# A change to a kernel

A Trainium2 kernel in raw Bass. Each change is traced through the code before it is run; then its result is given, and at the end why.

## The inputs

From the reference program:

~~~python
kernel_name = 'mk_perceiver_d1_seqx_r4_e4efa0'
~~~

The reference program's inputs, by name, type and shape:

~~~text
x: float32 [8, 64, 256]
ctx_1024: float32 [8, 1024, 256]
L0_xattn_Wq: float32 [256, 1024]
L0_xattn_Wkv: float32 [256, 2048]
L0_xattn_Wo: float32 [1024, 256]
L0_xattn_ln1_w: float32 [256]
L0_xattn_ln1_b: float32 [256]
L0_xattn_ln2_w: float32 [256]
L0_xattn_ln2_b: float32 [256]
L0_attn_norm_w: float32 [256]
L0_attn_norm_b: float32 [256]
L0_attn_W_in: float32 [256, 1024]
L0_attn_conv_w: float32 [512, 4]
L0_attn_conv_b: float32 [512]
L0_attn_x_proj_w: float32 [512, 33]
L0_attn_dt_w: float32 [512]
L0_attn_dt_b: float32 [512]
L0_attn_A_log: float32 [512, 16]
L0_attn_D: float32 [512]
L0_attn_W_out: float32 [512, 256]
L0_ffn_combine_weights: float32 [2048, 8]
L0_ffn_top_idx: int32 [512, 8]
L0_ffn_W1: float32 [8, 256, 1024]
L0_ffn_b1: float32 [8, 1024]
L0_ffn_W2: float32 [8, 1024, 256]
L0_ffn_b2: float32 [8, 256]
~~~

## The kernel

This version passes the check below. Parts that the changes do not touch are left out, as marked.

~~~python
from contextlib import ExitStack
import concourse.bass as bass
from concourse import mybir
F32 = mybir.dt.float32
F32R = mybir.dt.float32r
BF16 = mybir.dt.bfloat16
I32 = mybir.dt.int32
ALU = mybir.AluOpType
ACT = mybir.ActivationFunctionType
X = mybir.AxisListType.X
XY = mybir.AxisListType.XY
ds = bass.ds
P = 128
EPS = 1e-5
def perceiver_kernel(nc, x, ctx_in, Wq, Wkv, Wo, ln1_w, ln1_b, ln2_w, ln2_b,
                     norm_w, norm_b, W_in, conv_w, conv_b, x_proj_w, dt_w, dt_b, A_log, D_skip, W_out,
                     combine_w, top_idx, W1, b1, W2, b2, out):
    B, L, C = x.shape
    S = ctx_in.shape[1]
    INNER = Wq.shape[1]
    DH = 64
    HP = INNER // (2 * DH)
    CK = C // P
    SJ = S // P
    T = B * L
    TT = T // P
    BP = P // L
    DI = conv_w.shape[0]
    DT = DI // P
    TAPS = conv_w.shape[1]
    NS = A_log.shape[1]
    NX = x_proj_w.shape[1]
    E, _, FF = W1.shape
    FT = FF // P
    SC = top_idx.shape[0] // P
    RING = 4
    EG = E // RING
    ROUNDS = T // P
    SCALE = float(DH) ** -0.5
    GT = 4
    MISC = 8
    assert HP == MISC and C == 2 * P and P == 2 * L and SJ == 8 and TT * P == T == 512
    top = ExitStack()
    with top:
        def sem(name):
            return top.enter_context(nc.semaphore(name))
        def sb(stack, name, shape, dt=F32):
            return stack.enter_context(nc.sbuf_tensor(name, shape, dt))
        def row(v):
            return v.rearrange("(a d) -> a d", a=1)
        ident = sb(top, "ident", [P, P])
        x1 = sb(top, "x1", [P, TT, C])
        q_t = sb(top, "q_t", [P, HP, T])
        psum = top.enter_context(nc.psum_tensor("psum", [P, 8, 512], F32))
# ... lines 55 to 109 left out
        def part(*shape):
            size = 1
            for n in shape:
                size *= n
            view = room[:, used[0]:used[0] + size]
            used[0] += size
            return view.rearrange("p (a b) -> p a b", b=shape[-1])
        win = part(CK, 2 * DI)
        wout = part(DT, C)
        NR = 64 + NX
        wxp = part(DT, NR)
        convw = part(DT, TAPS)
        dvec = part(4, DT)
# ... lines 123 to 129 left out
        onehot = sb(lists, "onehot", [P, SC * E, P], BF16)
# ... lines 131 to 135 left out
        onetile = sb(mam, "onetile", [P, SC * E, TT], BF16)
        place_f = sb(mam, "place_f", [P, SC * E])
        tile_f = sb(mam, "tile_f", [P, SC * E])
        iota_i = sb(mam, "iota_i", [P, P], I32)
        iota_f = sb(mam, "iota_f", [P, P])
        before = sb(mam, "before", [P, P], BF16)
# ... lines 142 to 148 left out
        coef_hl = sb(mam, "coef_hl", [P, TT, E, 2], F32R)
        b1_rows = sb(mam, "b1_rows", [E * FT, P])
        b1_t = sb(mam, "b1_t", [P, E * FT])
        mres = sb(mam, "mres", [P, TT, C])
        conv = sb(mam, "conv", [P, DT, T])
# ... lines 154 to 167 left out
        front.close()
        w1, w2 = [sb(mam, "w1_0", [P, CK, FF])], [sb(mam, "w2_0", [P, FT, C])]
        sb(mam, "rest_of_front", [P, DT * B * (L + TAPS - 1) + TT * C + CK * T - CK * FF - FT * C])
        steps = ExitStack()
        dec = [sb(steps, f"dec{i}", [P, DT, T]) for i in range(2)]
        drive = [sb(steps, f"drive{i}", [P, DT, T]) for i in range(2)]
        steps.close()
        for i in (1, 2):
            w1.append(sb(mam, f"w1_{i}", [P, CK, FF]))
            w2.append(sb(mam, f"w2_{i}", [P, FT, C]))
        res = ExitStack()
        state = [sb(res, f"state{i}", [P, DT, T]) for i in range(2)]
        read = [sb(res, f"read{i}", [P, DT, T]) for i in range(2)]
        res.close()
        w1.append(sb(mam, "w1_3", [P, CK, FF]))
        w2.append(sb(mam, "w2_3", [P, FT, C]))
        xg_t = sb(mam, "xg_t", [P, CK, E, P])
        hid = sb(mam, "hid", [P, FT, P])
        sb(mam, "rest_of_res", [P, FT, P])
        oper = ExitStack()
        dts = sb(oper, "dts", [P, DT, T])
        dtx = sb(oper, "dtx", [P, DT, T])
        xc = sb(oper, "xc", [P, DT, T])
        zs = sb(oper, "zs", [P, DT, T])
        oper.close()
        coef_slot = sb(mam, "coef_slot", [P, E])
# ... lines 194 to 201 left out
        fmv = sb(mam, "fmv", [P, TT, 2])
        fvar = sb(mam, "fvar", [P, TT])
        frstd = sb(mam, "frstd", [P, TT])
        fhalf = sb(mam, "fhalf", [P, TT])
        mam.close()
        TWO = psum[:, 0:2, :]
        CUT = 364
        LG_A, LG_B = psum[:, 0:2, 0:CUT], psum[:, 2, 0:S + L - 2 * CUT]
        TP, PV, OC, MB = [psum[:, 3, :], psum[:, 4, :]], psum[:, 5, 0:C], psum[:, 6, :], psum[:, 7, :]
        XB = (0, 1, 3, 4)
        GB = (0, 6)
        ld_xlat, ld_vec, ld_wq, ld_wk, ld_wvo, ld_ctx = (sem(n) for n in (
            "ld_xlat", "ld_vec", "ld_wq", "ld_wk", "ld_wvo", "ld_ctx"))
        ld_vec2 = sem("ld_vec2")
        ld_mam, ld_idx, ld_comb, ld_b2, ld_out = (sem(n) for n in ("ld_mam", "ld_idx", "ld_comb", "ld_b2", "ld_out"))
        ld_e = [sem(f"ld_e{i}") for i in range(RING)]
        s_dve, s_pool, s_act, s_pe = sem("s_dve"), sem("s_pool"), sem("s_act"), sem("s_pe")
        s_apart, s_psc, s_lcur, m_rs, f_rs = (sem(n) for n in ("s_apart", "s_psc", "s_lcur", "m_rs", "f_rs"))
        s_id, s_pstat, s_pln, s_platt, s_pevac, s_pq, s_pqe, s_pwk, s_pwke, s_plo = (sem(n) for n in (
            "s_id", "s_pstat", "s_pln", "s_platt", "s_pevac", "s_pq", "s_pqe", "s_pwk", "s_pwke", "s_plo"))
        s_cst, s_cmv, s_cvar, s_crs, s_cnm, s_csh, s_cz, s_cw, s_cn, s_khi, s_klo, s_qcur = (sem(n) for n in (
            "s_cst", "s_cmv", "s_cvar", "s_crs", "s_cnm", "s_csh", "s_cz", "s_cw", "s_cn", "s_khi", "s_klo",
            "s_qcur"))
        s_misc, s_mhi, s_mlo = sem("s_misc"), sem("s_mhi"), sem("s_mlo")
        (s_lg, s_mx, s_nb, s_exp, s_tA, s_tB, s_tC, s_hA, s_hB, s_hC, s_lA, s_lB, s_lC,
         s_rd, s_pv, s_y, s_yt, s_yte, s_o, s_oe) = (sem("s_" + n) for n in (
             "lg mx nb exp tA tB tC hA hB hC lA lB lC rd pv y yt yte o oe").split())
        s_own = sem("s_own")
        s_den = sem("s_den")
        s_wo, s_woe = sem("s_wo"), sem("s_woe")
        (m_stat, m_ln, m_xt, m_xte, m_pad, m_xz, m_xze, m_tap, m_conv, m_xc, m_dbc, m_dhi, m_dlo, m_dt0, m_dtu, m_dta,
         m_dts, m_dtx, m_sel, m_aneg, m_b, m_bs, m_c, m_dec, m_z0, m_drv0, m_drv, m_scan, m_rd, m_acc, m_y, m_yo,
         m_x1m, m_res, m_out) = (sem("m_" + n) for n in (
             "stat ln xt xte pad xz xze tap conv xc dbc dhi dlo dt0 dtu dta dts dtx sel aneg b bs c dec z0 drv0 drv "
             "scan rd acc y yo x1m res out").split())
        r_idx, r_tab, r_oh, r_cnt, r_val, r_pre, r_pos, r_b1, r_b1e = (sem("r_" + n) for n in (
            "idx tab oh cnt val pre pos b1 b1e").split())
        (f_bn, f_stat, f_ln, f_hi_done, f_lo_done, f_hl, f_ct, f_cte, f_pick, f_turn, f_turned, f_cs, f_cse, f_gat, f_gate,
         f_h, f_he, f_o, f_os, f_oh, f_ol, f_sc, f_sce, f_b2, f_b2e, f_shift, f_all, f_fin, f_done) = (sem("f_" + n) for n in (
             "bn stat ln hi lo hl ct cte pick turn turned cs cse gat gate h he o os oh ol sc sce b2 b2e shift all fin done").split())
        def count(b, hp):
            return HP * b + hp + 1
        def back(b, slot, hp, n):
            if hp >= n:
                return b, slot, hp - n
            if isinstance(b, int) and b == 0:
                return None
            return b - 1, 1 - slot, hp - n + HP
        def apart(eng):
            eng.sem_inc(s_apart, 1)
        def misc_count(b, m):
            return MISC * b + m + 1
        def misc_dst(slot, m, hi):
            if m < 4:
                k, a = m // 2, m % 2
                return (qk_hi if hi else qk_lo)[slot][:, k, a * HP // 2:(a + 1) * HP // 2]\
                    .rearrange("p h a l -> p (h a l)")
            h, k = m % 4 // 2, m % 2
            return (kvt_hi if hi else kvt_lo)[slot][:, k, h * 512:(h + 1) * 512]
        first_groups = list(zip(list(range(4, MISC)) + list(range(4)), (7, 2, 0, 1, 3, 4, 5, 6)))
        def half(slot):
            return slice(slot * L, (slot + 1) * L)
        def all_steps(loops, body, drain):
            body(0, 0, True, None)
            with loops.Fori(0, B // 2 - 1) as p:
                body(2 * p + 1, 1, True, None)
                body(2 * p + 2, 0, True, p)
            body(B - 1, 1, False, None)
            drain(B, 0, B // 2 - 1)
        def further_rounds(eng, do_round):
            eng.wait_ge(r_pos, 2)
            longest = eng.value_load(most_i[0:1, 0:1], min_val=0, max_val=T)
            with eng.If(longest > P):
                with eng.Fori(1, ROUNDS) as r:
                    do_round(r)
        block = top.enter_context(nc.Block())
        @block.sync
        def _(sp):
# ... lines 280 to 304 left out
            with nc.allow_non_contiguous_dma(reason="four short vectors"):
                for i, v in enumerate((conv_b, dt_w, dt_b, D_skip)):
                    sp.dma_start(dvec[:, i, :], v.rearrange("(k p) -> p k", p=P)).then_inc(ld_mam, 16)
            sp.dma_start(a_neg[:], A_log.rearrange("(k p) n -> p k n", p=P)).then_inc(ld_mam, 16)
            with nc.allow_non_contiguous_dma(reason="two short vectors"):
# ... lines 310 to 314 left out
            def load_expert(e, i):
                sp.dma_start(w1[i][:], W1[ds(e, 1)].rearrange("a (k p) n -> p (a k) n", p=P)).then_inc(ld_e[i], 16)
                sp.dma_start(w2[i][:], W2[ds(e, 1)].rearrange("a (k p) n -> p (a k) n", p=P)).then_inc(ld_e[i], 16)
            sp.wait_ge(s_woe, B // 2)
            sp.dma_start(comb[:], combine_w[0:T, :].rearrange("(t p) e -> p t e", p=P)).then_inc(ld_comb, 16)
            sp.dma_start(b1_rows[:], b1.rearrange("e (f p) -> (e f) p", p=P)).then_inc(ld_comb, 16)
            sp.wait_ge(r_cnt, 1)
            sp.dma_start(b2_sb[:], b2).then_inc(ld_b2, 16)
            sp.wait_ge(m_conv, DT)
            sp.wait_ge(m_xz, 2 * DT)
            load_expert(0, 0)
            sp.wait_ge(m_scan, NS)
# ... lines 327 to 333 left out
            def more_loads(r):
                for e in range(E):
                    sp.wait_ge(f_o, E * r + e - RING + 1)
                    load_expert(e, e % RING)
# ... lines 338 to 343 left out
        def _(pool):
            done = [0]
            def link(ins):
                done[0] += 1
                ins.then_inc(s_pool, 1)
                pool.wait_ge(s_pool, done[0])
# ... lines 350 to 359 left out
            def queries(b):
                pool.wait_ge(s_misc, MISC * (b - 1) + 4)
                apart(pool)
                pool.wait_ge(s_lcur, 3 * b)
                apart(pool)
                for h in range(2):
                    rows = slice(h * DH, (h + 1) * DH)
                    pool.tensor_copy(q_cur[rows, :, h, :], q_t[rows, :, ds(b * L, L)]).then_inc(s_qcur, 1)
                    pool.wait_ge(s_qcur, 2 * b + h + 1)
            def latents(b, slot):
                rows = half(slot)
                flat = x_lat[:].rearrange("p t c -> p (t c)")
                pool.wait_ge(s_klo, b + 1)
                apart(pool)
                pool.tensor_copy(lat_cur[rows], flat[rows, ds((b - slot) * (C // BP), C)]).then_inc(s_lcur, 1)
                pool.wait_ge(s_lcur, 3 * b + 1)
                apart(pool)
                pool.tensor_scalar(cur_hi[rows], lat_cur[rows], 1.0, 0.0, ALU.mult, ALU.add).then_inc(s_lcur, 1)
                pool.wait_ge(s_lcur, 3 * b + 2)
                pool.tensor_tensor(cur_lo[rows], lat_cur[rows], cur_hi[rows].bitcast(F32), ALU.subtract)\
                    .then_inc(s_lcur, 1)
# ... lines 381 to 412 left out
            def body(b, slot, more, pair):
                if more:
                    queries(b + 1)
                    context(b + 1, 1 - slot)
                    latents(b + 1, 1 - slot)
                    pool.wait_ge(s_lcur, 3 * (b + 2))
# ... lines 419 to 423 left out
            pool.memset(xpad[:, :, :, 0:TAPS - 1], 0.0).then_inc(m_pad, 1)
            pool.tensor_tensor(pair_r[:], ident[0:NR, 0:NX], ident[0:NR, 64:NR], ALU.add).then_inc(m_sel, 1)
            pool.wait_ge(m_stat, 1)
            link(pool.tensor_scalar(tvar2[:], tmv[:, :, 1], 1.0 + EPS, EPS * EPS, ALU.mult, ALU.add))
# ... lines 428 to 440 left out
            for n in range(NS):
# ... lines 442 to 451 left out
                pool.memset(dec[i][:].rearrange("p a (b l) -> p (a b) l", l=L)[:, :, 0:1], 0.0).then_inc(m_z0, 1)
            pool.wait_ge(m_res, 1)
            pool.tensor_tensor(x1[:], x1[:], mres[:], ALU.add).then_inc(m_x1m, 1)
            pool.wait_ge(m_out, TT)
            link(pool.memset(fhalf[:], -0.5))
            pool.wait_ge(f_stat, 1)
# ... lines 458 to 460 left out
        def _(dve):
            done = [0]
            def link(ins):
                done[0] += 1
                ins.then_inc(s_dve, 1)
                dve.wait_ge(s_dve, done[0])
            def stats(src, st, mv, j_n):
                for j in range(j_n):
                    last = dve.bn_stats(st[:, j, :], src[:, j, :])
                link(last)
                for j in range(j_n):
                    last = dve.bn_aggr(mv[:, j, :], st[:, j, :])
                return last
            def ctx_stats(b, part):
                if part == 0:
                    dve.wait_ge(ld_ctx, 16 * (b + 1))
                for j in range(part * SJ // 2, (part + 1) * SJ // 2):
                    last = dve.bn_stats(cstat[:, j, :], ctx_nat[:, j, :])
                if part == 1:
                    last.then_inc(s_cst, 1)
                    dve.wait_ge(s_cst, b + 1)
                    apart(dve)
                    for j in range(SJ):
                        last = dve.bn_aggr(cmv[:, j, :], cstat[:, j, :])
                    last.then_inc(s_cmv, 1)
            def misc_lo(b, slot, m, turn=None, where=MB):
                dve.wait_ge(s_mhi, misc_count(b, m if turn is None else turn))
                dve.tensor_tensor(misc_dst(slot, m, False), where,
                                  misc_dst(slot, m, True).bitcast(F32), ALU.subtract).then_inc(s_mlo, 1)
            def ctx_scale(b):
                dve.wait_ge(s_csh, b + 1)
                for j in range(SJ):
                    last = dve.tensor_scalar(ctx_nat[:, j, :], ctx_nat[:, j, :], crstd[:, j:j + 1],
                                             cshift[:, j:j + 1], ALU.mult, ALU.add)
                last.then_inc(s_cz, 1)
# ... lines 496 to 513 left out
            def tail_lo(part, now):
                b, slot, hp = now
                u = hp % 2
                high, low, where, t0, t1 = {"A": (s_hA, s_lA, TP[0], 0, 4), "B": (s_hB, s_lB, TP[1], 4, 8),
                                            "C": (s_hC, s_lC, TP[0], 8, 9)}[part]
                dve.wait_ge(high, count(b, hp))
                rows = slice(0, P) if part != "C" else half(slot)
                dve.tensor_tensor(pt_lo[u][rows, t0:t1, :],
                                  where[rows, 0:(t1 - t0) * P].rearrange("p (t m) -> p t m", m=P),
                                  pt_hi[u][rows, t0:t1, :].bitcast(F32), ALU.subtract).then_inc(low, 1)
# ... lines 524 to 557 left out
            def body(b, slot, more, pair):
                for hp in range(HP):
                    step(b, slot, hp, True, more, pair)
            def drain(b, slot, pair):
                step(b, slot, 0, False, False, pair)
                for hp in (1, 2, 3):
                    p3 = back(b, slot, hp, 3)
                    if p3[0] is not b:
                        dve.wait_ge(s_yt, count(p3[0], p3[2]))
                        dve.tensor_copy(y_t[:], OC[:, 0:C].rearrange("p (k m) -> p k m", k=CK)).then_inc(s_yte, 1)
                    if hp == 3:
                        dve.wait_ge(s_wo, pair + 1)
                        dve.tensor_tensor(x1[:, ds(pair, 1), :], x1[:, ds(pair, 1), :], MB[:, 0:C].unsqueeze(1),
                                          ALU.add).then_inc(s_woe, 1)
# ... lines 572 to 590 left out
            for t in range(TT):
                last = dve.tensor_scalar(mres[:, t, :], x1[:, t, :], tmv[:, t, 0:1], trstd[:, t:t + 1],
                                         ALU.subtract, ALU.mult)
            last.then_inc(m_res, 1)
            dve.wait_ge(r_tab, 1)
            dve.wait_ge(r_idx, 1)
            dve.tensor_tensor(onetile[:], iota_f[:, 0:TT].unsqueeze(1).to_broadcast((P, SC * E, TT)),
                              tile_f[:].unsqueeze(2).to_broadcast((P, SC * E, TT)), ALU.is_equal)
            dve.tensor_tensor(onehot[:], iota_f[:].unsqueeze(1).to_broadcast((P, SC * E, P)),
                              place_f[:].unsqueeze(2).to_broadcast((P, SC * E, P)), ALU.is_equal).then_inc(r_oh, 1)
            for d in range(DT):
                dve.wait_ge(m_tap, d + 1)
# ... lines 603 to 608 left out
                ins.then_inc(m_conv, 1)
            dve.wait_ge(r_cnt, 1)
            counts = psum[:, 7, 0:TT * E].rearrange("p (e t) -> p t e", t=TT)
            dve.tensor_scalar(valid[:], counts, 1.0, None, ALU.min).then_inc(r_val, 1)
            dve.wait_ge(ld_comb, 32)
            dve.tensor_tensor(coef[:], counts, comb[:], ALU.mult).then_inc(r_val, 1)
            def picks(r):
                if not isinstance(r, int):
                    dve.wait_ge(f_cs, r)
                    dve.wait_ge(f_gat, EG * CK * r)
                    apart(dve)
                    dve.tensor_scalar(slot_of[:], slot_of[:], -float(P), None, ALU.add).then_inc(f_shift, 1)
                    dve.wait_ge(f_shift, r)
                    apart(dve)
                dve.tensor_tensor(pick[:].rearrange("p t e s -> p (t e) s"),
                                  iota_f[:].unsqueeze(1).to_broadcast((P, TT * E, P)),
                                  slot_of[:].rearrange("p t e -> p (t e)").unsqueeze(2).to_broadcast((P, TT * E, P)),
                                  ALU.is_equal).then_inc(f_pick, 1)
# ... lines 627 to 629 left out
            link(dve.tensor_tensor(slot_of[:], psum[:, 7, 64:64 + TT * E].rearrange("p (t e) -> p t e", e=E),
                                   valid[:], ALU.mult))
            dve.tensor_scalar(slot_of[:], slot_of[:], 1.0, None, ALU.subtract).then_inc(r_pos, 1)
            link(dve.tensor_reduce(most[:], psum[:, 7, 128:128 + E], X, ALU.max))
            dve.tensor_copy(most_i[:], most[:]).then_inc(r_pos, 1)
            dve.wait_ge(r_pos, 2)
            picks(0)
            dve.wait_ge(m_dt0, 1)
            for d in range(DT):
                last = dve.tensor_scalar(state[0][:, d, :], psum[:, 3, :], dvec[:, 1, d:d + 1], dvec[:, 2, d:d + 1],
                                         ALU.mult, ALU.add)
            last.then_inc(m_dtu, 1)
            dve.wait_ge(m_dtu, 1)
            for d in range(DT):
                dve.wait_ge(m_dta, d + 1)
                dve.scalar_tensor_tensor(out=dts[:, d, :], in0=state[0][:, d, :], scalar=0.0, in1=read[1][:, d, :],
                                         op0=ALU.max, op1=ALU.add).then_inc(m_dts, 1)
                dve.wait_ge(m_dts, d + 1)
                dve.tensor_tensor(dtx[:, d, :], dts[:, d, :], xc[:, d, :], ALU.mult).then_inc(m_dtx, 1)
# ... lines 649 to 652 left out
            for n in range(NS):
# ... lines 654 to 659 left out
                flat = "p a b -> p (a b)"
                dve.tensor_tensor_scan(state[i][:].rearrange(flat), dec[i][:].rearrange(flat),
                                       drive[i][:].rearrange(flat), 0.0, ALU.mult, ALU.add).then_inc(m_scan, 1)
                dve.wait_ge(m_scan, n + 1)
                dve.wait_ge(m_c, n + 1)
                if n >= 2:
                    dve.wait_ge(m_acc, n - 1)
                dve.tensor_tensor(read[i][:], state[i][:], psum[:, 5 + i:6 + i, :].to_broadcast((P, DT, T)),
                                  ALU.mult).then_inc(m_rd, 1)
            for d in range(DT):
                dve.wait_ge(m_acc, NS + d)
                link(dve.scalar_tensor_tensor(out=conv[:, d, :], in0=xc[:, d, :], scalar=dvec[:, 3, d:d + 1],
                                              in1=psum[:, d, :], op0=ALU.mult, op1=ALU.add))
                dve.tensor_tensor(conv[:, d, :], conv[:, d, :], zs[:, d, :], ALU.mult).then_inc(m_y, 1)
            dve.wait_ge(m_x1m, 1)
            for t in range(TT):
                dve.wait_ge(m_yo, t + 1)
                dve.tensor_tensor(x1[:, t, :], x1[:, t, :], psum[:, 4 + t, 0:C], ALU.add).then_inc(m_out, 1)
            for t in range(TT):
                dve.wait_ge(m_out, t + 1)
                dve.bn_stats(fstat[:, t, :], x1[:, t, :]).then_inc(f_bn, 1)
            for t in range(TT):
# ... lines 682 to 716 left out
            def next_round(r):
                picks(r)
                expert_round(r)
# ... lines 720 to 725 left out
        def _(act):
            for g in range(HP // 2):
                act.wait_ge(s_pwk, g + 1)
                act.activation(wk_t[:, 2 * g:2 * g + 2, :], TP[g % 2].rearrange("p (a c) -> p a c", c=C), ACT.Copy)\
                    .then_inc(s_pwke, 1)
            act.wait_ge(s_platt, 1)
            act.activation(latt[:], TWO, ACT.Copy).then_inc(s_pevac, 1)
            act.activation(latt_hi[:], TWO, ACT.Copy).then_inc(s_pevac, 1)
            for t in range(HP):
                act.wait_ge(s_pq, t + 1)
                act.activation(q_t[:, t, :], psum[:, 5 + t % 2, :], ACT.Copy).then_inc(s_pqe, 1)
            act.wait_ge(s_pqe, HP)
            act.wait_ge(s_id, 1)
            for h in range(2):
                rows = slice(h * DH, (h + 1) * DH)
                act.activation(q_cur[rows, :, h, :], q_t[rows, :, 0:L], ACT.Copy).then_inc(s_qcur, 1)
            def misc_hi(b, slot, m, turn=None, where=MB):
                act.wait_ge(s_misc, misc_count(b, m if turn is None else turn))
                act.activation(misc_dst(slot, m, True), where, ACT.Copy).then_inc(s_mhi, 1)
            def own_rows(b, slot):
                for src, dst in ((latt_hi, kvt_hi), (latt_lo, kvt_lo)):
                    act.activation(dst[slot][:, :, S:], src[:, :, ds(b * L, L)].bitcast(F32), ACT.Copy)\
                        .then_inc(s_own, 1)
# ... lines 749 to 753 left out
            def tail_hi(part, now):
                b, slot, hp = now
                u = hp % 2
                turned, high, where, t0, t1 = {"A": (s_tA, s_hA, TP[0], 0, 4), "B": (s_tB, s_hB, TP[1], 4, 8),
                                               "C": (s_tC, s_hC, TP[0], 8, 9)}[part]
                act.wait_ge(turned, count(b, hp))
                rows = slice(0, P) if part != "C" else half(slot)
                act.activation(pt_hi[u][rows, t0:t1, :],
                               where[rows, 0:(t1 - t0) * P].rearrange("p (t m) -> p t m", m=P), ACT.Copy)\
                    .then_inc(high, 1)
            def mean_value(now):
                b, slot, hp = now
                act.wait_ge(s_pv, count(b, hp))
                act.wait_ge(s_rd, count(b, hp))
                before = back(b, slot, hp, 1)
                if before:
                    act.wait_ge(s_yt, count(before[0], before[2]))
                act.activation(y_n[:], PV, ACT.Copy, scale=rden[slot][:, hp:hp + 1]).then_inc(s_y, 1)
            def keep_out(now, pair):
                b, slot, hp = now
                act.wait_ge(s_o, count(b, hp))
                if slot == 0 and pair is not None:
                    act.wait_ge(s_wo, pair + 1)
                act.activation(o_t[:, hp, slot * L:(slot + 1) * L], OC[:, C:C + L], ACT.Copy).then_inc(s_oe, 1)
            def step(b, slot, hp, live, more, pair):
                p1, p2, p3 = (back(b, slot, hp, n) for n in (1, 2, 3))
# ... lines 780 to 803 left out
            def body(b, slot, more, pair):
                for hp in range(HP):
                    step(b, slot, hp, True, more, pair)
            def drain(b, slot, pair):
                step(b, slot, 0, False, False, None)
                for hp in (1, 2):
                    p3 = back(b, slot, hp, 3)
                    mean_value(p3)
                    keep_out(p3, None)
# ... lines 813 to 815 left out
            act.wait_ge(m_aneg, 1)
            act.activation(a_neg[:], a_neg[:], ACT.Copy, scale=-1.0).then_inc(m_aneg, 1)
            act.wait_ge(m_xt, 2)
            act.activation(xn_t[:, 1, :], psum[:, 1, :], ACT.Identity, scale=nwb[:, 0, 1:2], bias=nwb[:, 1, 1:2])\
                .then_inc(m_xte, 1)
            act.wait_ge(m_pad, 2)
            for d in range(DT):
                act.wait_ge(m_xz, d + 1)
                act.activation(xpad[:, d, :, TAPS - 1:], psum[:, XB[d % 4], :].rearrange("p (b l) -> p b l", l=L),
                               ACT.Copy).then_inc(m_xze, 1)
                act.wait_ge(m_xze, d + 1)
                act.activation(conv[:, d, :].rearrange("p (b l) -> p b l", l=L), xpad[:, d, :, 0:L], ACT.Identity,
                               scale=convw[:, d, 0:1], bias=dvec[:, 0, d:d + 1]).then_inc(m_tap, 1)
            def gate(t):
                act.wait_ge(m_xz, DT + t + 1)
                act.activation(zs[:, t, :], psum[:, XB[(DT + t) % 4], :], ACT.Silu).then_inc(m_xze, 1)
            for d in range(DT):
                gate(d)
                act.wait_ge(m_conv, d + 1)
                act.activation(xc[:, d, :], conv[:, d, :], ACT.Silu).then_inc(m_xc, 1)
            act.wait_ge(r_b1, 1)
            act.activation(b1_t[:], psum[:, 6, 0:E * FT], ACT.Copy).then_inc(r_b1e, 1)
            act.wait_ge(m_dbc, 1)
            act.activation(dbc[:], psum[0:NR, 2, :], ACT.Copy).then_inc(m_dhi, 1)
            act.activation(exp_warm[:, 0:1], a_neg[:, 0, 0:1], ACT.Exp)
            act.wait_ge(m_dt0, 2)
            for d in range(DT):
                act.activation(read[0][:, d, :], psum[:, 2, :], ACT.Abs, scale=dvec[:, 1, d:d + 1],
                               bias=dvec[:, 2, d:d + 1]).then_inc(s_act, 1)
            for d in range(DT):
                act.wait_ge(s_act, d + 1)
# ... lines 847 to 850 left out
            def b_row(n):
                act.wait_ge(m_b, n + 1)
                if n == 2:
                    act.wait_ge(m_drv0, 1)
                elif n > 2:
                    act.wait_ge(m_drv, n - 2)
                act.activation(bmat[n % 2][:], psum[:, 4, :], ACT.Copy).then_inc(m_bs, 1)
            act.activation(exp_warm[:, 1:2], a_neg[:, 0, 0:1], ACT.Exp)
            for n in range(2):
                b_row(n)
            for n in range(NS):
                i = n % 2
                if n >= 2:
                    act.wait_ge(m_scan, n - 1)
                for d in range(DT):
                    if n == 0:
                        act.wait_ge(m_dts, d + 1)
                    last = act.activation(dec[i][:, d, :], dts[:, d, :], ACT.Exp, scale=a_neg[:, d, n:n + 1])
                last.then_inc(m_dec, 1)
                job = n - 5
                if 0 <= job < E:
                    act.wait_ge(f_turn, job + 1)
                    act.activation(pick_t[:, job, :], psum[:, 7, :], ACT.Copy).then_inc(f_turned, 1)
                elif job == E:
                    act.wait_ge(f_ct, 1)
                    act.activation(coef_t[:], psum[0:E, 7, :], ACT.Copy).then_inc(f_cte, 1)
                elif job == E + 1:
                    act.wait_ge(f_b2, 1)
                    act.activation(acc_t[:, 0, :], psum[:, 7, :], ACT.Copy).then_inc(f_b2e, 1)
                elif job == E + 2:
                    act.wait_ge(f_b2, 2)
                    act.activation(acc_t[:, 1, :], psum[:, 7, :], ACT.Copy).then_inc(f_b2e, 1)
                if n + 2 < NS:
                    b_row(n + 2)
            def turned(r, half):
                for e in range(half * RING, (half + 1) * RING):
                    act.wait_ge(f_turn, E * r + e + 1)
                    act.activation(pick_t[:, e, :], psum[:, 4 + e % RING, :], ACT.Copy).then_inc(f_turned, 1)
            def expert_round(r):
                for g in range(EG):
                    for k in range(CK):
                        act.wait_ge(f_gat, CK * EG * r + CK * g + k + 1)
                        act.activation(xg_t[:, k, g * RING:(g + 1) * RING, :],
                                       psum[:, GB[g] + k, :].rearrange("p (e s) -> p e s", s=P), ACT.Copy)\
                            .then_inc(f_gate, 1)
                with act.Fori(0, EG) as q:
                    for i in range(RING):
                        e = E * r + RING * q + i
                        for f in range(FT):
                            act.wait_ge(f_h, FT * e + f + 1)
                            act.activation(hid[:, f, :], psum[:, f % 4, 0:P], ACT.Gelu_apprx_tanh,
                                           bias=b1_t[:, ds(FT * (RING * q + i) + f, 1)]).then_inc(f_he, 1)
                        act.wait_ge(f_os, e + 1)
                        act.activation(o_hi[:], o_s[:], ACT.Copy).then_inc(f_oh, 1)
            for t in range(TT):
                act.wait_ge(f_ln, t + 1)
                act.activation(f_hi[:, t, :], f_nat[:, t, :], ACT.Copy).then_inc(f_hi_done, 1)
            expert_round(0)
            def next_round(r):
                turned(r, 0)
                turned(r, 1)
                expert_round(r)
            further_rounds(act, next_round)
        @block.tensor
        def _(pe):
            pe.wait_ge(s_id, 1)
            pe.wait_ge(ld_wk, 16)
            for g in range(HP // 2):
                if g >= 2:
                    pe.wait_ge(s_pwke, g - 1)
                for a in range(2):
                    for k in range(CK):
                        last = pe.transpose(TP[g % 2][:, (2 * a + k) * P:(2 * a + k + 1) * P],
                                            wk_nat[:, k, (2 * g + a) * P:(2 * g + a + 1) * P], ident[:])
                last.then_inc(s_pwk, 1)
            pe.wait_ge(s_pln, 1)
            for k in range(CK):
                for t in range(TT):
                    last = pe.transpose(psum[:, k, t * P:(t + 1) * P], x_lat[:, t, k * P:(k + 1) * P], ident[:])
            last.then_inc(s_platt, 1)
            pe.wait_ge(s_pevac, 1)
# ... lines 932 to 939 left out
            def misc(b, slot, m, after=None, where=MB):
# ... lines 941 to 952 left out
                else:
# ... lines 954 to 956 left out
                    for j in range(4):
                        last = pe.transpose(where[:, j * P:(j + 1) * P], ctx_nat[:, 4 * h + j, k * P:(k + 1) * P],
                                            ident[:])
                last.then_inc(s_misc, 1)
            pe.wait_ge(s_pwke, HP // 2)
# ... lines 962 to 967 left out
            def logits(b, slot, hp):
                for k in range(CK):
                    for q, x_ in ((qk_hi, kvt_hi), (qk_hi, kvt_lo), (qk_lo, kvt_hi)):
                        w = q[slot][:, k, hp].rearrange("p a l -> p (a l)")
                        first, final = k == 0 and q is qk_hi and x_ is kvt_hi, k == CK - 1 and q is qk_lo
                        for n in range(3):
                            x0, x1_ = n * CUT, min((n + 1) * CUT, S + L)
                            last = pe.matmul(psum[:, n, 0:x1_ - x0], w, x_[slot][:, k, x0:x1_],
                                             start=first, stop=final)
                last.then_inc(s_lg, 1)
# ... lines 978 to 1015 left out
            def turn_value(now):
                b, slot, hp = now
                pe.wait_ge(s_y, count(b, hp))
                before = back(b, slot, hp, 1)
                if before:
                    pe.wait_ge(s_oe, count(before[0], before[2]))
                for k in range(CK):
                    last = pe.transpose(OC[:, k * P:(k + 1) * P], y_n[:, k * P:(k + 1) * P], ident[:])
                last.then_inc(s_yt, 1)
            def head_out(now):
                b, slot, hp = now
                pe.wait_ge(s_yte, count(b, hp))
                for h in range(2):
                    for k in range(CK):
                        last = pe.matmul(OC[h * DH:(h + 1) * DH, C:C + L],
                                         wv[:, k, (2 * hp + h) * DH:(2 * hp + h + 1) * DH],
                                         y_t[:, k, h * L:(h + 1) * L], start=(k == 0), stop=(k == CK - 1))
                last.then_inc(s_o, 1)
            def out_proj(pair, seen, first=0, final=HP):
                pe.wait_ge(s_oe, HP * (2 * pair + 1) + final)
                pe.wait_ge(s_mlo, seen)
                for hp in range(first, final):
                    last = pe.matmul(MB[:, 0:C], o_t[:, hp, :], wo[:, hp, :], start=(hp == 0), stop=(hp == HP - 1))
                if final == HP:
                    last.then_inc(s_wo, 1)
# ... lines 1041 to 1065 left out
            def body(b, slot, more, pair):
                for hp in range(HP):
                    step(b, slot, hp, True, more, pair)
            def drain(b, slot, pair):
                step(b, slot, 0, False, False, None)
                turn_value(back(b, slot, 1, 3))
                times_rows(back(b, slot, 1, 2))
                head_out(back(b, slot, 1, 3))
                out_proj(pair, MISC * B, 0, HP - 2)
                turn_value(back(b, slot, 2, 3))
                head_out(back(b, slot, 2, 3))
                out_proj(pair, MISC * B, HP - 2, HP)
            pe.wait_ge(ld_wvo, 48)
            all_steps(pe, body, drain)
            for t in range(TT):
                pe.wait_ge(m_ln, t + 1)
                for k in range(CK):
                    last = pe.transpose(psum[:, k, t * P:(t + 1) * P], xn[:, t, k * P:(k + 1) * P], ident[:])
                    if t == TT - 1:
                        last.then_inc(m_xt, 1)
            pe.wait_ge(m_xte, 2)
            def in_proj(t):
                if t >= 4:
                    pe.wait_ge(m_xze, t - 3)
                for k in range(CK):
                    last = pe.matmul(psum[:, XB[t % 4], :], win[:, k, t * P:(t + 1) * P], xn_t[:, k, :],
                                     start=(k == 0), stop=(k == CK - 1))
                last.then_inc(m_xz, 1)
            for t in range(2 * DT):
                if t == DT:
                    pe.wait_ge(r_oh, 1)
                    for e in range(E):
                        for j in range(SC):
                            last = pe.matmul(psum[:, 7, e * TT:(e + 1) * TT], onehot[:, j * E + e, :],
                                             onetile[:, j * E + e, :], start=(j == 0), stop=(j == SC - 1))
                    last.then_inc(r_cnt, 1)
                in_proj(t)
            def list_slots():
                pe.wait_ge(r_val, 2)
                upto = psum[:, 7, 64:64 + TT * E].rearrange("p (t e) -> p t e", e=E)
                pe.matmul(upto, before[:], valid[:], start=True, stop=False)
                for t in range(TT - 1):
                    pe.matmul(upto[:, t + 1:, :], ones[:], valid[:, t:t + 1, :].to_broadcast((P, TT - 1 - t, E)),
                              start=False, stop=(t == TT - 2))
                for t in range(TT):
                    last = pe.matmul(psum[:, 7, 128:128 + E], ones[:], valid[:, t, :], start=(t == 0),
                                     stop=(t == TT - 1))
                last.then_inc(r_pre, 1)
            pe.wait_ge(ld_comb, 32)
            pe.transpose(psum[:, 6, 0:E * FT], b1_rows[:], ident[0:E * FT, 0:E * FT]).then_inc(r_b1, 1)
            for d in range(DT):
                pe.wait_ge(m_xc, d + 1)
                last = pe.matmul(psum[0:NR, 2, :], wxp[:, d, :], xc[:, d, :], start=(d == 0), stop=(d == DT - 1))
            last.then_inc(m_dbc, 1)
            list_slots()
            def spread(where, r):
                same = pair_r[:, r:r + 1].to_broadcast((NR, P))
                return pe.matmul(where, same, dbc[:], start=True, stop=True)
            pe.wait_ge(m_dlo, 1)
            pe.wait_ge(m_sel, 1)
            spread(psum[:, 2, :], 0)
            pe.wait_ge(m_xze, 2 * DT)
            spread(psum[:, 3, :], 0).then_inc(m_dt0, 2)
            def spread_in(n):
                if n >= 1:
                    pe.wait_ge(m_bs, n)
                spread(psum[:, 4, :], 1 + n).then_inc(m_b, 1)
            def spread_out(n):
                if n >= 2:
                    pe.wait_ge(m_rd, n - 1)
                spread(psum[:, 5 + n % 2, :], 1 + NS + n).then_inc(m_c, 1)
            def turn_pick(e, bank):
                for t in range(TT):
                    last = pe.transpose(psum[:, bank, t * P:(t + 1) * P], pick[:, t, e, :].bitcast(F32), ident[:])
                last.then_inc(f_turn, 1)
            pe.wait_ge(r_b1e, 1)
            spread_in(0)
            spread_out(0)
            spread_out(1)
            spread_in(1)
            spread_in(2)
            for n in range(NS):
                if n + 3 < NS:
                    spread_in(n + 3)
                if n + 2 < NS:
                    spread_out(n + 2)
                pe.wait_ge(m_rd, n + 1)
                for d in range(DT):
                    last = pe.matmul(psum[:, d, :], ident[:], read[n % 2][:, d, :], start=(n == 0),
                                     stop=(n == NS - 1))
                    if n == NS - 1:
# ... lines 1157 to 1167 left out
                elif job == E:
                    pe.wait_ge(f_turned, E)
                    for t in range(TT):
                        last = pe.transpose(psum[0:E, 7, t * P:(t + 1) * P], coef[:, t, :], ident[:])
                    last.then_inc(f_ct, 1)
                elif job == E + 1:
# ... lines 1174 to 1179 left out
            def turn_picks(r, half):
                for e in range(half * RING, (half + 1) * RING):
                    if half == 1:
                        pe.wait_ge(f_turned, E * r + e - RING + 1)
                    turn_pick(e, 4 + e % RING)
# ... lines 1185 to 1194 left out
            def slot_weights(r):
                pe.wait_ge(f_hl, 1)
                if not isinstance(r, int):
                    pe.wait_ge(f_turned, E * r + RING + 1)
                for e in range(E):
                    for t in range(TT):
                        last = pe.matmul(psum[:, 4, 2 * e:2 * e + 2], pick[:, t, e, :], coef_hl[:, t, e, :],
                                         start=(t == 0), stop=(t == TT - 1))
                last.then_inc(f_cs, 1)
            def expert_round(r):
# ... lines 1205 to 1213 left out
                def to_tokens(q, i):
                    pe.wait_ge(f_ol, E * r + RING * q + i + 1)
                    if i == 0:
                        pe.wait_ge(f_gate, CK * EG * (r + 1))
                        pe.wait_ge(f_sce, CK * (EG * r + q + 1))
                    for k in range(CK):
                        for part in (o_hi, o_lo):
                            last = pe.matmul(psum[:, 6 + k, :], part[:, k * P:(k + 1) * P],
                                             pick_t[:, ds(RING * q + i, 1), :].rearrange("p e t -> p (e t)"),
                                             start=(i == 0 and part is o_hi), stop=(i == RING - 1 and part is o_lo))
                    return last
                apart(pe)
                with pe.Fori(0, EG) as q:
                    for i in range(RING):
                        e = E * r + RING * q + i
                        pe.wait_ge(ld_e[i], 32 * (EG * r + q + 1))
                        for f in range(FT):
                            if f >= 4:
                                pe.wait_ge(f_he, FT * e + f - 3)
                            for k in range(CK):
                                last = pe.matmul(psum[:, f % 4, 0:P], w1[i][:, k, f * P:(f + 1) * P],
# ... lines 1235 to 1237 left out
                        if i > 0:
                            to_tokens(q, i - 1)
                        pe.wait_ge(f_he, FT * (e + 1))
                        if i == 0:
                            pe.wait_ge(f_cse, r + 1)
# ... lines 1243 to 1246 left out
                    to_tokens(q, RING - 1).then_inc(f_sc, 1)
            pe.wait_ge(m_out, TT)
            slot_weights(0)
            pe.wait_ge(f_lo_done, TT)
            expert_round(0)
            def next_round(r):
                pe.wait_ge(f_pick, r + 1)
                pe.wait_ge(f_sce, CK * (EG * r + 1))
                turn_picks(r, 0)
                turn_picks(r, 1)
                slot_weights(r)
                expert_round(r)
# ... lines 1259 to 1264 left out
_INS = ['x', 'ctx_1024', 'L0_xattn_Wq', 'L0_xattn_Wkv', 'L0_xattn_Wo', 'L0_xattn_ln1_w', 'L0_xattn_ln1_b',
# ... lines 1266 to 1269 left out
_OUTS = [((8, 64, 256), 'float32')]
def kernel(**inputs):
# ... lines 1272 to 1277 left out
    for name in _INS:
        a = _np.ascontiguousarray(inputs[name])
        arrays[f"in_{name}_dram"] = a
        args.append(nc.dram_tensor(f"in_{name}_dram", a.shape, _mybir.dt.from_np(a.dtype), kind="ExternalInput").ap())
    for i, (shape, dtype) in enumerate(_OUTS):
        dt = _mybir.dt.from_np(_np.dtype(dtype))
        args.append(nc.dram_tensor(f"out_{i}_dram", shape, dt, kind="ExternalOutput").ap())
# ... lines 1285 to 1289 left out
~~~

## The check

Each version is built for the chip and then run in the instruction-level simulator with its race detector on. The run must end, and the outputs must be finite and agree with the reference within bounds. A version can fail by a data race, a semaphore race, a deadlock, NaN or inf, wrong values, a read of memory that it has not written, or a refusal by the build. The simulator fills memory that was never written with NaN and refuses most reads of bytes that still belong to an earlier tile.

## Change 1, to the kernel above

~~~diff
--- before.py
+++ after.py
@@ -208,7 +208,7 @@
         CUT = 364
         LG_A, LG_B = psum[:, 0:2, 0:CUT], psum[:, 2, 0:S + L - 2 * CUT]
         TP, PV, OC, MB = [psum[:, 3, :], psum[:, 4, :]], psum[:, 5, 0:C], psum[:, 6, :], psum[:, 7, :]
-        XB = (0, 1, 3, 4)
+        XB = (0, 1, 3, 6)
         GB = (0, 6)
         ld_xlat, ld_vec, ld_wq, ld_wk, ld_wvo, ld_ctx = (sem(n) for n in (
             "ld_xlat", "ld_vec", "ld_wq", "ld_wk", "ld_wvo", "ld_ctx"))
@@ -231,9 +231,9 @@
         s_wo, s_woe = sem("s_wo"), sem("s_woe")
         (m_stat, m_ln, m_xt, m_xte, m_pad, m_xz, m_xze, m_tap, m_conv, m_xc, m_dbc, m_dhi, m_dlo, m_dt0, m_dtu, m_dta,
          m_dts, m_dtx, m_sel, m_aneg, m_b, m_bs, m_c, m_dec, m_z0, m_drv0, m_drv, m_scan, m_rd, m_acc, m_y, m_yo,
-         m_x1m, m_res, m_out) = (sem("m_" + n) for n in (
+         m_x1m, m_res, m_zs, m_out) = (sem("m_" + n) for n in (
              "stat ln xt xte pad xz xze tap conv xc dbc dhi dlo dt0 dtu dta dts dtx sel aneg b bs c dec z0 drv0 drv "
-             "scan rd acc y yo x1m res out").split())
+             "scan rd acc y yo x1m res zs out").split())
         r_idx, r_tab, r_oh, r_cnt, r_val, r_pre, r_pos, r_b1, r_b1e = (sem("r_" + n) for n in (
             "idx tab oh cnt val pre pos b1 b1e").split())
         (f_bn, f_stat, f_ln, f_hi_done, f_lo_done, f_hl, f_ct, f_cte, f_pick, f_turn, f_turned, f_cs, f_cse, f_gat, f_gate,
@@ -636,7 +636,7 @@
             picks(0)
             dve.wait_ge(m_dt0, 1)
             for d in range(DT):
-                last = dve.tensor_scalar(state[0][:, d, :], psum[:, 3, :], dvec[:, 1, d:d + 1], dvec[:, 2, d:d + 1],
+                last = dve.tensor_scalar(state[0][:, d, :], psum[:, 5, :], dvec[:, 1, d:d + 1], dvec[:, 2, d:d + 1],
                                          ALU.mult, ALU.add)
             last.then_inc(m_dtu, 1)
             dve.wait_ge(m_dtu, 1)
@@ -666,6 +666,7 @@
                     dve.wait_ge(m_acc, n - 1)
                 dve.tensor_tensor(read[i][:], state[i][:], psum[:, 5 + i:6 + i, :].to_broadcast((P, DT, T)),
                                   ALU.mult).then_inc(m_rd, 1)
+            dve.wait_ge(m_zs, 1)
             for d in range(DT):
                 dve.wait_ge(m_acc, NS + d)
                 link(dve.scalar_tensor_tensor(out=conv[:, d, :], in0=xc[:, d, :], scalar=dvec[:, 3, d:d + 1],
@@ -826,15 +827,11 @@
                 act.wait_ge(m_xze, d + 1)
                 act.activation(conv[:, d, :].rearrange("p (b l) -> p b l", l=L), xpad[:, d, :, 0:L], ACT.Identity,
                                scale=convw[:, d, 0:1], bias=dvec[:, 0, d:d + 1]).then_inc(m_tap, 1)
-            def gate(t):
-                act.wait_ge(m_xz, DT + t + 1)
-                act.activation(zs[:, t, :], psum[:, XB[(DT + t) % 4], :], ACT.Silu).then_inc(m_xze, 1)
             for d in range(DT):
-                gate(d)
                 act.wait_ge(m_conv, d + 1)
                 act.activation(xc[:, d, :], conv[:, d, :], ACT.Silu).then_inc(m_xc, 1)
             act.wait_ge(r_b1, 1)
-            act.activation(b1_t[:], psum[:, 6, 0:E * FT], ACT.Copy).then_inc(r_b1e, 1)
+            act.activation(b1_t[:], psum[:, 5, 0:E * FT], ACT.Copy).then_inc(r_b1e, 1)
             act.wait_ge(m_dbc, 1)
             act.activation(dbc[:], psum[0:NR, 2, :], ACT.Copy).then_inc(m_dhi, 1)
             act.activation(exp_warm[:, 0:1], a_neg[:, 0, 0:1], ACT.Exp)
@@ -867,6 +864,10 @@
                         act.wait_ge(m_dts, d + 1)
                     last = act.activation(dec[i][:, d, :], dts[:, d, :], ACT.Exp, scale=a_neg[:, d, n:n + 1])
                 last.then_inc(m_dec, 1)
+                if n == 0:
+                    for d in range(DT):
+                        act.wait_ge(m_xz, DT + d + 1)
+                        act.activation(zs[:, d, :], psum[:, XB[d % 4], :], ACT.Copy).then_inc(m_xze, 1)
                 job = n - 5
                 if 0 <= job < E:
                     act.wait_ge(f_turn, job + 1)
@@ -882,6 +883,8 @@
                     act.activation(acc_t[:, 1, :], psum[:, 7, :], ACT.Copy).then_inc(f_b2e, 1)
                 if n + 2 < NS:
                     b_row(n + 2)
+            act.wait_ge(m_xze, 2 * DT)
+            act.activation(zs[:], zs[:], ACT.Silu).then_inc(m_zs, 1)
             def turned(r, half):
                 for e in range(half * RING, (half + 1) * RING):
                     act.wait_ge(f_turn, E * r + e + 1)
@@ -1091,15 +1094,14 @@
                     last = pe.matmul(psum[:, XB[t % 4], :], win[:, k, t * P:(t + 1) * P], xn_t[:, k, :],
                                      start=(k == 0), stop=(k == CK - 1))
                 last.then_inc(m_xz, 1)
-            for t in range(2 * DT):
-                if t == DT:
-                    pe.wait_ge(r_oh, 1)
-                    for e in range(E):
-                        for j in range(SC):
-                            last = pe.matmul(psum[:, 7, e * TT:(e + 1) * TT], onehot[:, j * E + e, :],
-                                             onetile[:, j * E + e, :], start=(j == 0), stop=(j == SC - 1))
-                    last.then_inc(r_cnt, 1)
+            for t in range(DT):
                 in_proj(t)
+            pe.wait_ge(r_oh, 1)
+            for e in range(E):
+                for j in range(SC):
+                    last = pe.matmul(psum[:, 7, e * TT:(e + 1) * TT], onehot[:, j * E + e, :],
+                                     onetile[:, j * E + e, :], start=(j == 0), stop=(j == SC - 1))
+            last.then_inc(r_cnt, 1)
             def list_slots():
                 pe.wait_ge(r_val, 2)
                 upto = psum[:, 7, 64:64 + TT * E].rearrange("p (t e) -> p t e", e=E)
@@ -1112,7 +1114,7 @@
                                      stop=(t == TT - 1))
                 last.then_inc(r_pre, 1)
             pe.wait_ge(ld_comb, 32)
-            pe.transpose(psum[:, 6, 0:E * FT], b1_rows[:], ident[0:E * FT, 0:E * FT]).then_inc(r_b1, 1)
+            pe.transpose(psum[:, 5, 0:E * FT], b1_rows[:], ident[0:E * FT, 0:E * FT]).then_inc(r_b1, 1)
             for d in range(DT):
                 pe.wait_ge(m_xc, d + 1)
                 last = pe.matmul(psum[0:NR, 2, :], wxp[:, d, :], xc[:, d, :], start=(d == 0), stop=(d == DT - 1))
@@ -1124,8 +1126,10 @@
             pe.wait_ge(m_dlo, 1)
             pe.wait_ge(m_sel, 1)
             spread(psum[:, 2, :], 0)
-            pe.wait_ge(m_xze, 2 * DT)
-            spread(psum[:, 3, :], 0).then_inc(m_dt0, 2)
+            pe.wait_ge(r_b1e, 1)
+            spread(psum[:, 5, :], 0).then_inc(m_dt0, 2)
+            for t in range(DT, 2 * DT):
+                in_proj(t)
             def spread_in(n):
                 if n >= 1:
                     pe.wait_ge(m_bs, n)
@@ -1138,11 +1142,12 @@
                 for t in range(TT):
                     last = pe.transpose(psum[:, bank, t * P:(t + 1) * P], pick[:, t, e, :].bitcast(F32), ident[:])
                 last.then_inc(f_turn, 1)
-            pe.wait_ge(r_b1e, 1)
             spread_in(0)
+            spread_in(1)
+            pe.wait_ge(m_dtu, 1)
             spread_out(0)
+            pe.wait_ge(m_xze, 2 * DT)
             spread_out(1)
-            spread_in(1)
             spread_in(2)
             for n in range(NS):
                 if n + 3 < NS:
~~~

### Trace

1. The hunks in order.
- `XB` goes from `(0, 1, 3, 4)` to `(0, 1, 3, 6)`: the fourth in-projection bank is 6, not 4.
- Semaphore `m_zs` is added to the `m_` tuple and its name string.
- DVE reads `psum[:, 5, :]`, not bank 3, when it fills `state[0]`.
- DVE gains `dve.wait_ge(m_zs, 1)` before the `conv`/`zs` loop.
- ACT loses `gate`; the `b1_t` copy reads bank 5, not 6.
- ACT gains, at `n == 0`, four Copies of z from `XB[d % 4]` into `zs`, each incrementing `m_xze`.
- ACT gains, after the scan loop, a wait `m_xze >= 2 * DT` and one in-place Silu over `zs`, incrementing `m_zs`.
- PE runs only `in_proj(0..DT-1)` before and around the counts matmuls; counts follow all of them.
- PE transposes b1 into bank 5.
- PE waits `r_b1e`, spreads row 0 into bank 5, then runs `in_proj(DT..2*DT-1)`.
- PE's `spread_in(1)` moves ahead of the `spread_out` calls; waits `m_dtu >= 1` and `m_xze >= 2 * DT` come before `spread_out(0)` and `spread_out(1)`.

2. Sizes. Scan accumulation writes `psum[:, d, :]` for d in 0..DT-1, B uses bank 4, C uses banks 5 and 6, the jobs use bank 7. The modulus-4 ring `XB` matches DT = 4 (DI = 512). So `m_xze` must reach 8 and `m_xz` 8.

3. Names. The tuple reads `m_x1m, m_res, m_zs, m_out` and the string `x1m res zs out`, so each name keeps its own semaphore. Roughly 150 semaphores are named in the printed code, against the 256 on the core, of which some are reserved.

4. Bank 6 as the in-projection's fourth bank: is its last reader finished when `in_proj(3)` writes it? Earlier, `OC` is bank 6. DVE's `y_t` copy of `OC` is covered by `pe.wait_ge(s_yte, ...)` in `head_out`, and ACT's `o_t` copy by `pe.wait_ge(s_oe, HP * (2 * pair + 1) + final)` in the last `out_proj`. PE has observed both before the mamba part starts.

5. First pass of the in-projection. t = 0..3 write banks 0, 1, 3, 6 with no wait. ACT waits `m_xz` d+1 and copies `XB[d % 4]` to `xpad`, raising `m_xze` to 1, 2, 3, 4. Producer and consumer share `XB`. Banks 0 and 1 held the transposed xn before; `pe.wait_ge(m_xte, 2)` precedes all of it, unchanged.

6. Second pass. `in_proj(4)` writes bank 0 after `m_xze >= 1`, `in_proj(5)` bank 1 after 2, `in_proj(6)` bank 3 after 3, `in_proj(7)` bank 6 after 4. Those four values come only from the conv evacuations, since the z copies come later. Does that ask ACT for something behind PE? ACT's conv loop needs only `m_xz` 1..4 and `m_pad`, so it does not. Meanwhile ACT reads bank 2 for Abs and DVE reads bank 5; neither is written by these matmuls, so no bank collision arises.

7. Bank 5 through its uses. PE's last attention tenant is `PV`; ACT reads it in `mean_value`, and PE waits `s_y` in `turn_value`. Then the b1 transpose writes bank 5 and raises `r_b1`; ACT copies it and raises `r_b1e`. PE waits `r_b1e >= 1` before `spread(psum[:, 5, :], 0)`. DVE waits `m_dt0 >= 1`, and the single increment of 2 is attached to that spread. PE then waits `m_dtu >= 1`, carried by the last of DVE's four reads, before `spread_out(0)` overwrites the bank. PE matmuls complete in program order per the Trainium skill's TensorE page, so the bank 2 spread is also done when `m_dt0` rises. Each handover has a wait.

8. Can the new `r_b1e` wait block? ACT reaches the b1 copy after the xc loop, which needs `m_conv`; DVE's taps need `m_tap` and `r_oh`'s producers. DVE issues `r_oh` before its conv loop, and PE's counts wait for it after `in_proj(3)`. PE issues the b1 transpose before its `m_xc` waits. ACT then copies b1 before waiting for `m_dbc`. The order is consistent, with no cycle.

9. `list_slots` waits `r_val >= 2`; DVE gets there after four conv taps and `r_cnt`. The taps need `m_tap`, produced in the ACT conv loop, independent of the z half. SP waits `r_cnt`, `m_conv`, then `m_xz >= 2 * DT` before loading expert 0 over the front buffers. That value now arrives later, but `in_proj(7)` waits on nothing from SP that is not already issued, `ld_comb` included. The wait still protects `xn_t`, and `rest_of_front` keeps `dec` and `drive` outside that range.

10. The scan preamble. PE: `spread_in(0)` gives `m_b` = 1; `spread_in(1)` waits `m_bs >= 1`, from ACT's `b_row(0)`, which needs only `m_b >= 1`; `m_b` = 2 then releases `b_row(1)`. ACT enters n = 0, waits `m_dts` 1..4, writes `dec[0]`, raises `m_dec`. It then waits `m_xz` 5..8, already raised because in_proj precedes `spread_in(0)` on PE. The copies read 0, 1, 3, 6 and take `m_xze` to 8. PE passes `m_xze >= 8`, issues `spread_out(1)` into bank 6 and `spread_in(2)` into bank 4 after `m_bs >= 2`.

11. Could `b_row(2)` close a loop? It waits `m_b >= 3`, which follows `m_xze` = 8, already given earlier in ACT's stream, and `m_drv0 >= 1`. The writer of `m_drv0` is in left-out lines; its natural inputs, `dtx` and `bmat[0]`, are ready by then. DVE's n = 0 read needs `m_c >= 1`, given by `spread_out(0)`, which only waited on `m_dtu`. No printed edge turns back.

12. Accumulators. At n = 0 PE writes banks 0..3 with `start` after `m_rd >= 1`, and it has already passed `m_xze >= 8`, so the z values in banks 0, 1, 3 are read out. Bank 2's Abs reads precede `m_dts`, hence `m_rd`. Bank 4 no longer carries an in-projection, so `spread_in(0)` follows the last attention use of `TP[1]`; the exact wait there is in the left-out `times_rows`, but the former `in_proj(3)` wrote bank 4 even earlier on PE, with no such later wait before it.

13. A middle trip, n = 8: ACT waits `m_scan >= 7`, writes `dec[0]`, does job 3, then `b_row(10)`; nothing there is altered. PE's `spread_in(11)` and `spread_out(10)` continue the same numbering, because the preamble still issued in 0, 1, 2 and out 0, 1.

14. `zs`. Four Copies write fp32 slices, four disjoint d. After the loop ACT waits `m_xze >= 8`, so the same-engine read-after-write is ordered by semaphore. The in-place Silu covers 2048 elements with identical input and output patterns, within the 64K SBUF free size. DVE waits `m_zs >= 1` before multiplying by `zs[:, d, :]`. DVE does not wait for it before its last `m_rd`, so ACT's loop, which needs `m_scan` up to NS-2, can finish. Copy then Silu gives the same value as Silu from PSUM.

15. Later lifetimes. `zs` is written later than before; the tensors printed after `oper.close()` (`fmv`, `fhalf`, and so on) are written in the final stage, after `m_y` or `m_out`. `win` must now survive through `picks(0)`, since `in_proj(4..7)` run after `list_slots`. The allocation of `pick` and the origin of `room` are left out, so no overlap can be shown; every printed overlay over the front is guarded by `m_xz >= 2 * DT`.

16. Weighing. The riskiest new access is the reuse of banks 5 and 6: closed by `pe.wait_ge(r_b1e, 1)`, `pe.wait_ge(m_dtu, 1)` and `pe.wait_ge(m_xze, 2 * DT)`. The deferred gate is closed by `dve.wait_ge(m_zs, 1)`. No cycle, missing wait or illegal operand was found in printed lines; the residue is the unseen placement of `room` and unseen waits. The forecast is a pass.

Verdict before the run: it passes the check (chance of passing: 83 in 100).

### Result

The version passed the check.

## Why change 1 passed

A near version deadlocked:

~~~text
DeadlockException: Deadlock detected!
simulate(): machine quiescent with 52 timeline(s) still parked — deadlock:
  core 0 I-104: parked on SemWait { wait: SyncWait { sync_type: semaphore, id: 201, ant_name: Some("m_scan"), wait_mode: sem_ge_imm, wait_value: Some(16), wait_reg: None }, receive_overhead_ns: 0 }
  core 0 I-1535: parked on SemWait { wait: SyncWait { sync_type: semaphore, id: 198, ant_name: Some("m_z0"), wait_mode: sem_ge_imm, wait_value: Some(1), wait_reg: None }, receive_overhead_ns: 11 }
[cut]
~~~

From that version to this one:

~~~diff
--- before.py
+++ after.py
@@ -1144,9 +1144,9 @@
                 last.then_inc(f_turn, 1)
             spread_in(0)
+            spread_in(1)
             pe.wait_ge(m_dtu, 1)
             spread_out(0)
             pe.wait_ge(m_xze, 2 * DT)
             spread_out(1)
-            spread_in(1)
             spread_in(2)
             for n in range(NS):
~~~

The easiest place to break was the PE preamble before the scan, where moving the z half makes PE wait for ACT in the middle of a PE-to-ACT exchange. PE runs `pe.wait_ge(m_xze, 2 * DT)` before `spread_out(1)`. With DT = 4 this needs 8, and counts 5 to 8 come only from the Copies at `n == 0` of ACT's scan loop. ACT reaches that loop only after `for n in range(2): b_row(n)`, and `b_row(1)` waits `m_b >= 2`, which `spread_in(1)` supplies.

In this version `spread_in(1)` stands directly after `spread_in(0)`. It needs only `m_bs >= 1`, from `b_row(0)`, so ACT is released before PE stops at `m_xze`.

The near version issued `spread_in(1)` after that wait, so PE needed ACT's Copies and ACT needed PE's second `m_b`. That rule comes from the code. The message ends in a deadlock but is cut: the two waits it prints, `m_scan` at 16 and `m_z0` at 1, are likely downstream, and the PE/ACT pair is not printed.

In the kernel before the change, `spread_in(1)` also followed that wait. There the z evacuations were in `gate`, which ACT ran before any `b_row`, so no cycle existed.

The trace in hindsight. The forecast was right. Step 10 decided it: "`m_b` = 2 then releases `b_row(1)`", before ACT enters n = 0 and PE passes `m_xze >= 8`. It followed the exact chain the near version broke, though it did not remark that the position of `spread_in(1)` is what prevents a cycle. Step 11 partly guessed at the unseen writer of `m_drv0`, step 12 leaned on the left-out `times_rows` for bank 4, and step 15 could not see where `room` is placed or where `pick` is allocated. The pass settles these for the simulator run of the check: no deadlock, race or overlap was reported. A chip run was not run.

To carry over. When evacuations move later in one engine's stream, list every wait that engine meets before them, and check that the engine waiting for those evacuations issues the matching increments before it stops; here `spread_in(1)` had to precede `pe.wait_ge(m_xze, 2 * DT)`.
